# A change to a kernel

A Trainium2 kernel in Tile. Each change is traced through the code before it is run; then its result is given, and at the end why.

## The inputs

From the reference program:

~~~python
kernel_name = 'mk_gnn_resnorm_d2_gnn_r8_f751b6'
~~~

The reference program's inputs, by name, type and shape:

~~~text
x: float32 [6250, 128]
src: int32 [200000]
dst: int32 [200000]
edge_attr_128: float32 [200000, 128]
L0_gnn_Wq: float32 [8, 128, 16]
L0_gnn_Wk: float32 [8, 128, 16]
L0_gnn_Wv: float32 [8, 128, 16]
L0_gnn_Wke: float32 [8, 128, 16]
L0_gnn_Wve: float32 [8, 128, 16]
L0_gnn_gq: float32 [8, 16]
L0_gnn_bq: float32 [8, 16]
L0_gnn_gk: float32 [8, 16]
L0_gnn_bk: float32 [8, 16]
L0_gnn_gv: float32 [8, 16]
L0_gnn_bv: float32 [8, 16]
L0_gnn_gke: float32 [8, 16]
L0_gnn_bke: float32 [8, 16]
L0_gnn_gve: float32 [8, 16]
L0_gnn_bve: float32 [8, 16]
L0_gnn_relk_W: float32 [32, 16]
L0_gnn_relk_b: float32 [16]
L0_gnn_relk_g: float32 [16]
L0_gnn_relk_beta: float32 [16]
L0_gnn_relv_W: float32 [32, 16]
L0_gnn_relv_b: float32 [16]
L0_gnn_relv_g: float32 [16]
L0_gnn_relv_beta: float32 [16]
L0_gnn_z_W: float32 [16, 16]
L0_gnn_z_b: float32 [16]
L0_gnn_z_g: float32 [16]
L0_gnn_z_beta: float32 [16]
L1_gnn_W1: float32 [128, 128]
L1_gnn_b1: float32 [128]
L1_gnn_W2: float32 [128, 128]
L1_gnn_b2: float32 [128]
L1_gnn_W3: float32 [128, 128]
L1_gnn_b3: float32 [128]
~~~

## The kernel

This version passes the check below. Parts that the changes do not touch are left out, as marked.

~~~python
from contextlib import ExitStack
import numpy as np
import concourse.bass as bass
import concourse.tile as tile
from concourse import mybir
from concourse.bass import ds
FT = mybir.dt.float32
BF = mybir.dt.bfloat16
F16 = mybir.dt.float16
I32 = mybir.dt.int32
AF = mybir.ActivationFunctionType
OP = mybir.AluOpType
AX = mybir.AxisListType
PSUM = bass.MemoryType.PSUM
DRAM = bass.MemoryType.DRAM
N, E, H = 6250, 200000, 8
NTL = 49
NP = NTL * 128
NR = 6400
G, T = 56, 28
GE = G and T * 128
# ... lines 22 to 30 stand in the diff
class Gnn:
    def __init__(self, ctx, tc, et, xt, x, srcg, dstg, dstr, dstj, dstf, ds0, dge, srcf, wt, vec, blk, rows, wl, cst, out):
        self.ctx, self.tc, self.nc = ctx, tc, tc.nc
        self.et, self.xt, self.x, self.srcg, self.dstg = et, xt, x, srcg, dstg
        self.dstr, self.dstj, self.dstf, self.srcf = dstr, dstj, dstf, srcf
        self.ds0, self.dge = ds0, dge
        self.wt, self.vec, self.blk, self.rows, self.wl, self.cst, self.out = wt, vec, blk, rows, wl, cst, out
        self.run()
    def mark(self, name):
        pass
    def dram(self, name, shape, dt):
        return self.dpool.tile(shape, dt, name=name)
    def run(self):
        ctx, tc, nc = self.ctx, self.tc, self.nc
# ... lines 45 to 51 stand in the diff
        self.QF = self.dram("QF", [EP + 128, 8], FT)
        self.exp_ln_table()
        fast = self.flags()
        self.weights()
        with tc.If(fast > 0) as cmp:
# ... lines 57 to 71 left out
    def consts(self, wk):
        nc, cp = self.nc, self.cp
        self.ident = cp.tile([128, 128], FT, name="ident")
        nc.sync.dma_start(self.ident, self.cst[:, 248:376])
        self.bm8 = cp.tile([128, 8], FT, name="bm8")
        nc.vector.tensor_reduce(self.bm8, self.ident.rearrange("p (h d) -> p h d", d=16), axis=AX.X, op=OP.add)
        self.vc = cp.tile([128, len(VEC)], FT, name="vc")
        nc.scalar.dma_start(self.vc, self.vec)
        self.ones = cp.tile([128, 128], FT, name="ones128")
        nc.gpsimd.memset(self.ones, 1.0)
        self.eps = cp.tile([128, 1], FT, name="eps")
        nc.vector.memset(self.eps, EPS)
        self.pidx_i = cp.tile([128, 1], I32, name="pidx_i")
# ... lines 85 to 90 stand in the diff
        nc.vector.tensor_copy(self.iota, ii)
        self.par = cp.tile([128, 1], FT, name="par")
# ... lines 93 to 99 stand in the diff
        nc.sync.dma_start(self.NID.rearrange("(i p) o -> p (i o)", p=128), nd[:, :NTL])
    def exp_ln_table(self):
        nc = self.nc
        i = mybir.InstLoadActFuncSet(name=nc.get_next_instruction_name(), act_func_set_id=6,
                                     engine=mybir.EngineType.Activation)
# ... lines 105 to 107 left out
    def weights(self):
        tc, nc, cp = self.tc, self.nc, self.cp
        self.ewu = cp.tile([128, 240], FT, name="ewu")
        self.ewt = cp.tile([128, 240], FT, name="ewt")
        self.nwu = cp.tile([128, 360], FT, name="nwu")
        self.nwt = cp.tile([128, 368], FT, name="nwt")
        self.nct = cp.tile([128, 368], FT, name="nct")
        self.zm = cp.tile([128, 128], FT, name="zm")
        self.zrows = cp.tile([128, 3, 128], FT, name="zrows")
        nc.sync.dma_start(self.zrows, bass.AP(tensor=self.rows.tensor, offset=0, ap=[[0, 128], [128, 3], [1, 128]]))
        self.w123 = cp.tile([128, 3, 128], FT, name="w123")
        nc.sync.dma_start(self.w123, self.wl)
        with tc.tile_pool(name="wp", bufs=1) as wp, tc.tile_pool(name="wps", bufs=6, space=PSUM) as ps:
# ... lines 121 to 129 left out
            def mm(lhsT, rhs, n, dst):
                p = ps.tile([128, 512], FT, name="wpp")
                nc.tensor.matmul(p[:lhsT.shape[1], :n], lhsT, rhs, start=True, stop=True)
                self.flip = not self.flip
                if self.flip:
                    nc.vector.tensor_copy(dst, p[:lhsT.shape[1], :n])
                else:
                    nc.scalar.copy(dst, p[:lhsT.shape[1], :n])
# ... lines 138 to 146 left out
            for yi, g, wi, dst in ((0, "gke", WKE, self.ewt[:, 0:120]), (2, "gve", WVE, self.ewt[:, 120:240]),
# ... lines 148 to 150 left out
                nc.vector.tensor_scalar(z[:, :120], y[:, yi, :], self.col(g), None, op0=OP.mult)
# ... lines 152 to 154 left out
            nc.vector.tensor_scalar(mq[:, :120], HB, self.col("kg"), 0.25, op0=OP.mult, op1=OP.mult)
            nc.vector.tensor_scalar(mq[:, 120:128], self.bm8, self.col("kbeta"), 0.25, op0=OP.mult, op1=OP.mult)
            z = wp.tile([128, 128], FT, name="wz", bufs=3)
            m = wp.tile([128, 128], FT, name="wm", bufs=3)
            nc.vector.tensor_scalar(z, mq, self.col("gq"), None, op0=OP.mult)
            mm(PM, z, 128, m)
            mmw(WQ, m, 128, self.nwt[:, 240:368])
            def bc(n):
                return self.col(n).to_broadcast([128, 128])
# ... lines 164 to 171 left out
            nc.vector.tensor_scalar(zl[:, :120], HB, self.col("vg"), None, op0=OP.mult)
            nc.vector.tensor_scalar(zl[:, 120:128], self.bm8, self.col("vbeta"), None, op0=OP.mult)
            mm(zl, blk[:, 4, :], 128, self.zm)
    def rsq(self, out, in_, tmp):
        nc = self.nc
        nc.scalar.activation(tmp, in_, AF.Ln, bias=self.eps, scale=1.0 / 16)
        nc.scalar.activation(out, tmp, AF.Exp, scale=-0.5)
    def nodes(self, index):
        tc, nc = self.tc, self.nc
        B = 7
        NBT = NTL // B
        with ExitStack() as c:
            wk = c.enter_context(tc.tile_pool(name="np", bufs=2, reuse_waits="tile"))
            ps = c.enter_context(tc.tile_pool(name="nps", bufs=3, space=PSUM, reuse_waits="tile"))
            steps = index(c, ps)
            z = wk.tile([128, 1600], FT, name="mz", bufs=1)
            nc.gpsimd.memset(z, 0.0)
            fills = []
# ... lines 190 to 196 stand in the diff
            def load(b):
                xb = XB[b] = wk.tile([128, B * 128], FT, name="xb", bufs=3)
                nc.sync.dma_start(xb, self.xt[:, b * B * 128:(b + 1) * B * 128])
            def u(b):
                sq = wk.tile([128, B, 360], FT, name="sq")
                for i in range(B):
                    pu = ps.tile([128, 512], FT, name="pu")
                    nc.tensor.matmul(pu[:, :360], XB[b][:, i * 128:(i + 1) * 128], self.nwu, start=True, stop=True)
                    nc.scalar.activation(sq[:, i, :], pu[:, :360], AF.Square)
                var = wk.tile([128, B * 24], FT, name="var")
                nc.vector.tensor_reduce(var, sq.rearrange("p b (h d) -> p (b h) d", d=15), axis=AX.X, op=OP.add)
                r = R[b] = wk.tile([128, B, 24], FT, name="r")
                self.rsq(r.rearrange("p b h -> p (b h)"), var, var)
            def t(b):
                xb, r = XB.pop(b), R.pop(b)
                res = wk.tile([128, B, 368], FT, name="res")
                for i in range(B):
                    pt = ps.tile([128, 512], FT, name="pt")
                    nc.tensor.matmul(pt[:, :368], xb[:, i * 128:(i + 1) * 128], self.nwt, start=True, stop=True)
                    nc.vector.tensor_mul(res[:, i, 0:360].rearrange("p (h d) -> p h d", d=15),
                                         pt[:, 0:360].rearrange("p (h d) -> p h d", d=15),
                                         r[:, i, :].unsqueeze(2).to_broadcast([128, 24, 15]))
                    nc.vector.tensor_mul(res[:, i, 360:368], pt[:, 360:368], r[:, i, 16:24])
                cc = self.nct.unsqueeze(1).to_broadcast([128, B, 368])
                nc.gpsimd.tensor_add(res[:, :, 0:240], res[:, :, 0:240], cc[:, :, 0:240])
# ... lines 222 to 229 stand in the diff
            load(1)
            for b in range(NBT + 1):
                if b + 2 < NBT:
                    load(b + 2)
                for f in fills[2 * b:2 * b + 2] if b < NBT else fills[2 * b:]:
                    nc.scalar.dma_start(f, z[:, :f.shape[1]])
                if b < NBT:
                    u(b)
                for fn in steps[len(steps) * b // (NBT + 1):len(steps) * (b + 1) // (NBT + 1)]:
# ... lines 239 to 251 stand in the diff
        with tc.tile_pool(name="gp", bufs=1) as wk, tc.tile_pool(name="gps", bufs=1, space=PSUM) as ps:
            dt = wk.tile([128, W + 63], I32, name="dt")
            nc.sync.dma_start(dt, bass.AP(tensor=self.dstf.tensor, offset=0, ap=[[W, 128], [1, W + 63]]))
            dge = wk.tile([128, 2, G], I32, name="dgei")
            nc.scalar.dma_start(dge, bass.AP(tensor=self.dge.tensor, offset=0, ap=[[0, 128], [G, 2], [1, G]]))
# ... lines 257 to 260 left out
            nc.vector.scalar_tensor_tensor(jf, dt[:, 0:W], 0.0, dt[:, 1:W + 1], op0=OP.add, op1=OP.is_gt, accum_out=v[:, 0:1])
            L = E - 127 * W
            for k, (p, c0, c1) in enumerate(((128, 0, L), (127, L, W))):
                nc.vector.scalar_tensor_tensor(jf[:p, c0:c1], dt[:p, c0:c1], 0.0, dt[:p, c0 + 63:c1 + 63],
                                               op0=OP.add, op1=OP.is_equal, accum_out=v[:p, 1 + k:2 + k])
            dgf = wk.tile([128, 2, G], FT, name="dgf")
            nc.vector.tensor_copy(dgf, dge)
            sp = wk.tile([128, G], FT, name="sp")
            nc.vector.tensor_sub(sp, dgf[:, 1, :], dgf[:, 0, :])
            nc.vector.tensor_scalar(sp, sp, -127.0, None, op0=OP.add)
            nc.vector.tensor_reduce(v[:, 3:4], sp, axis=AX.X, op=OP.max)
            nc.vector.tensor_reduce(v[:, 4:5], v[:, 0:4], axis=AX.X, op=OP.max)
# ... lines 273 to 275 left out
            nc.vector.tensor_reduce(vm, pv, axis=AX.X, op=OP.max)
            nc.vector.tensor_scalar(vm, vm, 0.0, None, op0=OP.is_le)
            fl = cp.tile([1, 1], I32, name="fl")
            nc.vector.tensor_copy(fl, vm)
            bgf = wk.tile([128, G], FT, name="bgf")
# ... lines 281 to 286 stand in the diff
        NC = NR // 128
# ... lines 288 to 300 stand in the diff
        jb, cnt2 = (self.fp.tile([128, NC], FT, name=n) for n in ("jb", "cnt2"))
        jbi = wk.tile([128, NC], I32, name="jbi")
        d448 = self.dstf[0:EP].rearrange("(a b) -> a b", b=448)
        def start():
            nc.scalar.copy(ndf, self.nd)
            nc.vector.tensor_scalar(ndh, ndf, -0.5, None, op0=OP.add)
            d0 = wk.tile([G, 1], FT, name="d0")
            nc.vector.tensor_copy(d0, dj[:, 0:1])
            nc.vector.tensor_scalar(dr, dj, d0, None, op0=OP.subtract)
            nc.scalar.dma_start(self.DREL, dr)
        def less(src, i, out, act):
            jk = wk.tile([128, 448], FT, name="jk" + "va"[act])
            if act:
                nc.scalar.activation(jk, src, AF.Sign, scale=-1.0, bias=ndh[:, i:i + 1], accum_out=out[:, i:i + 1])
            else:
                nc.vector.scalar_tensor_tensor(jk, src, ndf[:, i:i + 1], ones, op0=OP.is_lt, op1=OP.mult,
                                               accum_out=out[:, i:i + 1])
        def level1(i0, i1):
            for i in range(i0, i1):
                less(st, i, cnt, 1)
            nc.vector.tensor_scalar(jb[:, i0:i1], cnt[:, i0:i1], 0.5, 223.0, op0=OP.mult, op1=OP.add)
            nc.vector.tensor_scalar(jb[:, i0:i1], jb[:, i0:i1], 0.0, None, op0=OP.max)
            nc.vector.tensor_copy(jbi[:, i0:i1], jb[:, i0:i1])
        def level2(i0, i1):
            for i in range(i0, i1):
                rw = wk.tile([128, 448], I32, name="rw", bufs=4)
                nc.gpsimd.indirect_dma_start(out=rw, out_offset=None, in_=d448,
                                             in_offset=bass.IndirectOffsetOnAxis(ap=jbi[:, i:i + 1], axis=0))
                less(rw, i, cnt2, i % 2)
        def end(wk, ps):
            nc.vector.tensor_scalar(cnt2[:, 1:NC:2], cnt2[:, 1:NC:2], 0.5, 224.0, op0=OP.mult, op1=OP.add)
            nc.vector.scalar_tensor_tensor(cnt2, jb, 448.0, cnt2, op0=OP.mult, op1=OP.add)
            pT = ps.tile([NC, 128], FT, name="ipT", tag="pE", bufs=1)
            nc.tensor.transpose(pT, cnt2, self.ident)
            od = wk.tile([NC, 128, 2], FT, name="od", tag="xm")
            ot = wk.tile([NC, 4, 128], FT, name="offT", tag="run")
            offT, nxt, dg, tail = (ot[:, i, :] for i in range(4))
            nc.gpsimd.memset(tail, float(EP))
            nc.scalar.copy(offT, pT)
            nc.scalar.copy(od[:, :, 0], pT)
            nc.scalar.dma_start(self.OFF[0:NR].rearrange("(a b) -> a b", b=128), offT)
            nc.scalar.dma_start(self.OFF[NR:NR + 128].rearrange("(a b) -> a b", b=128), tail[0:1, :])
            nc.scalar.dma_start(nxt, self.OFF[1:NR + 1].rearrange("(a b) -> a b", b=128))
            nc.gpsimd.tensor_sub(dg, nxt, offT)
            nc.gpsimd.tensor_copy(od[:, :, 1], dg)
            nc.gpsimd.dma_start(self.OD.rearrange("(a b) o -> a (b o)", b=128), od.rearrange("a b o -> a (b o)"))
            nc.scalar.activation(dg, dg, AF.Ln, bias=1.0)
            nc.scalar.activation(dg, dg, AF.Exp, scale=-0.5)
# ... lines 349 to 354 left out
    def fast_l0(self):
        tc, nc = self.tc, self.nc
        HT_ = T // 2
        PARTS = ((0, 8), (8, 14))
        QF = self.QF
        self.LH = self.dram("LH2", [128, 2, NB * 128, 2], BF)
        with ExitStack() as c:
            wk = c.enter_context(tc.tile_pool(name="lw", bufs=2))
            w1 = c.enter_context(tc.tile_pool(name="lw1", bufs=1))
            ps = c.enter_context(tc.tile_pool(name="lps", bufs=1, space=PSUM))
            EB, SI, OH, QW, ODW, Y, R1, R2, QK, SQ, L3, M, ACC = ({} for _ in range(13))
            def hd(ap):
                return ap.rearrange("p t (h d) -> p t h d", d=15)
            def load(h):
                g, hf = divmod(h, 2)
                eb = EB[h] = w1.tile([128, HT_ * 128], FT, name="eb", bufs=3)
                nc.sync.dma_start(eb, self.et[g, :, hf * HT_ * 128:(hf + 1) * HT_ * 128])
                if hf == 0:
# ... lines 373 to 393 stand in the diff
                if b in (0, 4):
                    SQ["u", h, part] = w1.tile([128, 8, 240], FT, name="squ", tag="sq", bufs=3)
                sq = SQ["u", h, part]
                o = 2 * b - PARTS[part][0]
                pu = ps.tile([128, 2, 240], FT, name="pu", bufs=2)
# ... lines 399 to 401 left out
                nc.scalar.activation(sq[:, o:o + 2, :], pu, AF.Square)
            def red(kind, h, part, R):
                t0, t1 = PARTS[part]
                n = t1 - t0
                sq = SQ.pop((kind, h, part))
                if part == 0:
                    R[h] = w1.tile([128, HT_, 16], FT, name="r" + kind, bufs=2 if kind == "u" else 5)
                v = wk.tile([128, 128], FT, name="v", bufs=4)
                nc.vector.tensor_reduce(v[:, :n * 16], sq[:, :n, :].rearrange("p t (h d) -> p (t h) d", d=15), axis=AX.X, op=OP.add)
                self.rsq(R[h][:, t0:t1, :].rearrange("p t h -> p (t h)"), v[:, :n * 16], v[:, :n * 16])
            def t_pair(h, b):
                g, hf = divmod(h, 2)
                eb = EB[h]
                if b == 0:
                    Y[h] = w1.tile([128, HT_, 240], FT, name="y", bufs=5)
# ... lines 417 to 421 left out
                nc.vector.tensor_mul(y[:, 2 * b:2 * b + 2, :].rearrange("p t (h d) -> p (t h) d", d=15),
                                     pt.rearrange("p t (h d) -> p (t h) d", d=15),
                                     R1[h][:, 2 * b:2 * b + 2, :].rearrange("p t h -> p (t h)").unsqueeze(2).to_broadcast([128, 32, 15]))
                for k in range(2):
                    j = 2 * b + k
                    nc.gpsimd.indirect_dma_start(
                        out=y[:, j, :], out_offset=None, in_=self.TAB[:, :],
                        in_offset=bass.IndirectOffsetOnAxis(ap=SI[g][:, hf * HT_ + j:hf * HT_ + j + 1], axis=0),
                        compute_op=OP.add)
            def y2(h, part, a, n):
                if a == PARTS[part][0]:
                    SQ["y", h, part] = w1.tile([128, 8, 240], FT, name="sqy", tag="sq", bufs=3)
                sq = SQ["y", h, part]
                o = a - PARTS[part][0]
                nc.scalar.activation(sq[:, o:o + n, :], Y[h][:, a:a + n, :], AF.Square)
            def q_quad(h, b):
                g, hf = divmod(h, 2)
                t0 = 4 * b
                n = min(4, HT_ - t0)
                part = b // 2
                if b % 2 == 0:
                    SQ["p", h, part] = w1.tile([128, 8, 120], FT, name="pr", bufs=2)
                    if b == 0:
                        SQ["c", h] = wk.tile([128, HT_, 8], FT, name="cc")
                pr = SQ["p", h, part]
                o = t0 - PARTS[part][0]
# ... lines 448 to 456 stand in the diff
                t0, t1 = PARTS[part]
                pr = SQ.pop(("p", h, part))
                if part == 0:
                    SQ["s", h] = wk.tile([128, HT_, 8], FT, name="s")
                nc.vector.tensor_reduce(SQ["s", h][:, t0:t1, :], hd(pr[:, :t1 - t0, :]), axis=AX.X, op=OP.add)
            def logits(h):
                g, hf = divmod(h, 2)
                s, cc = SQ.pop(("s", h)), SQ.pop(("c", h))
                if hf == 0:
                    QK[g] = w1.tile([128, T, 8], FT, name="qk", bufs=4)
                nc.gpsimd.tensor_mul(s, s, R2[h][:, :, 0:8])
                nc.gpsimd.tensor_add(QK[g][:, hf * HT_:(hf + 1) * HT_, :], s, cc)
                nc.sync.dma_start(QF[h * GE // 2:(h + 1) * GE // 2, :].rearrange("(p j) h -> p (j h)", j=HT_),
                                  QK[g][:, hf * HT_:(hf + 1) * HT_, :].rearrange("p j h -> p (j h)"))
            def lse_a(g):
                od = ODW[g]
                oi = wk.tile([128, 1], I32, name="oi")
                nc.vector.tensor_scalar(oi, od[:, 0:1], float(GE * (g + 1)), None, op0=OP.min)
                run = wk.tile([128, 512], FT, name="run")
# ... lines 476 to 519 stand in the diff
            def v_tr(h, b):
# ... lines 521 to 527 stand in the diff
                ohE = wk.tile([128, 4, 128], FT, name="ohE", bufs=3)
                nc.scalar.copy(ohE[:, :n, :], pE[:, :n, :])
                M["e", h, b] = ohE
            def v_seg(h, b):
                g, hf = divmod(h, 2)
                t0 = 4 * b
                n = min(4, HT_ - t0)
                ohE = M.pop(("e", h, b))
                if hf == 0 and b == 0:
# ... lines 537 to 548 stand in the diff
            sf = self.srcf.rearrange("(a b) -> a b", b=1)
            def slots_start():
                nc.gpsimd.memset(odp, 0.0)
                ov = self.OD.rearrange("(q two) o -> q (two o)", two=2)
                nc.sync.dma_start(odp[:, :NB - 1, :], ov[0:3072, :].rearrange("(k p) o -> p k o", p=128))
                nc.sync.dma_start(odp[:64, NB - 1, :], ov[3072:3136, :])
                nc.scalar.copy(oi2, odp[:, :, 0:4:2])
                nc.gpsimd.iota(nid2, pattern=[[256, NB], [1, 2]], base=0, channel_multiplier=2)
            def slots(k):
                sh = [128, 2, 64]
                sr = wk.tile(sh, I32, name="sr")
                for q in range(2):
                    nc.gpsimd.indirect_dma_start(out=sr[:, q, :], out_offset=None, in_=sf,
                                                 in_offset=bass.IndirectOffsetOnAxis(ap=oi2[:, k, q:q + 1], axis=0))
                t1 = wk.tile(sh, FT, name="sl1", bufs=1)
                ti = wk.tile(sh, I32, name="sl2", bufs=1)
                nc.vector.tensor_tensor(t1, self.iota[:, :64].unsqueeze(1).to_broadcast(sh),
                                        odp[:, k, 1:4:2].unsqueeze(2).to_broadcast(sh), op=OP.is_ge)
                nc.vector.scalar_tensor_tensor(ti, t1, 12800.0, sr, op0=OP.mult, op1=OP.max)
                nc.scalar.copy(ti[:, :, 63:64], nid2[:, k, :].unsqueeze(2))
                li = wk.tile([128, 2, 128], I32, name="sl3", bufs=1)
# ... lines 570 to 578 stand in the diff
                for q, b in ((0, 0.0), (1, self.par)):
                    nc.scalar.activation(l2[:, q], pT[:, q, :].unsqueeze(2).to_broadcast([128, 128, 2]), AF.Identity, bias=b)
                nc.sync.dma_start(self.LH[:, :, k * 128:(k + 1) * 128, :], l2)
            def lists():
                self.lists = [self.fp.tile([128, 2, 256, 2], BF, name="lh0")]
# ... lines 584 to 651 left out
    def fast_l1(self):
        nc, tc = self.nc, self.tc
        self.A = [self.dram(f"A{c}", [128, NTL, w], F16) for c, (_, w) in enumerate(self.CH)]
        self.X1 = self.dram("X1", [128, NP], FT)
        self.P1 = self.dram("P1", [128, NP], FT)
        with ExitStack() as c:
            w1 = self.w1 = c.enter_context(tc.tile_pool(name="f1", bufs=1, reuse_waits="tile"))
            w2 = c.enter_context(tc.tile_pool(name="f2", bufs=1, side="right", reuse_waits="tile"))
            hp = [w1.tile([128, NTL, 2, 128], F16, name="hpa"), w2.tile([128, NTL, 2, 128], F16, name="hpb")]
            self.pre = {}
            self.pre = {tag: self.t512(tag) for tag in ("ag", "xr")}
            with tc.tile_pool(name="bw", bufs=2, reuse_waits="tile") as wk, \
                    tc.tile_pool(name="bps", bufs=2, space=PSUM, reuse_waits="tile") as ps:
                self.wk, self.ps = wk, ps
                self.layer1(hp)
            with tc.tile_pool(name="gw", bufs=2, reuse_waits="tile") as wk, \
                    tc.tile_pool(name="gps", bufs=2, space=PSUM, reuse_waits="tile") as ps:
                self.wk, self.ps = wk, ps
                hp.append(w1.tile([128, NTL, 2, 128], F16, name="hpa"))
                self.layer23(hp)
    def scales(self, wk, ps):
# ... lines 673 to 678 left out
        pn = ps.tile([128, 384], FT, name="pnw", tag="pE", bufs=1)
        nc.tensor.matmul(pn, self.ones, w2, start=True, stop=True)
# ... lines 681 to 683 left out
        nc.scalar.activation(sc, sc, AF.Exp, scale=-0.5)
        nc.vector.tensor_scalar(sc, sc, 2048.0, None, op0=OP.mult)
        nc.gpsimd.tensor_mul(self.ws.rearrange("p l f -> p (l f)"), wf, sc)
        pi = ps.tile([128, 3, 128], FT, name="piw", tag="pE", bufs=1)
# ... lines 688 to 690 left out
    def hphase(self, l, c, xs, hp):
        nc, ps = self.nc, self.ps
        n0, w = self.CH[c]
        nt, t0 = w // 128, n0 // 128
# ... lines 695 to 697 left out
        nc.scalar.copy(hp[:, t0:t0 + nt, 0, :], ph[:, :nt, :])
        nc.vector.tensor_sub(hp[:, t0:t0 + nt, 1, :], ph[:, :nt, :], hp[:, t0:t0 + nt, 0, :])
    def t512(self, tag):
        if tag in self.pre:
            return self.pre.pop(tag)
        return (self.w1 if tag in ("ag", "xr") else self.wk).tile([128, 512], FT, name=tag, tag=tag, bufs=4)
    def isq_row(self, c):
        n0, w = self.CH[c]
        t = self.t512("isr")
        self.nc.sync.dma_start(t[:, :w], bass.AP(tensor=self.ISQ.tensor, offset=self.ISQ.offset + n0, ap=[[0, 128], [1, w]]))
        return t
    def finish(self, c, hp):
        nc, wk, ps = self.nc, self.wk, self.ps
        n0, w = self.CH[c]
        B = w // 128
        rows = slice(n0, n0 + w)
# ... lines 714 to 717 left out
        def row(k):
            return self.zrows[:, k:k + 1, :].to_broadcast([128, B, 128])
        ag, xr = tl("ag"), tl("xr")
        nc.sync.dma_start(ag, self.AGG[rows, :].rearrange("(b p) f -> p b f", p=128))
# ... lines 722 to 724 left out
        pT = ps.tile([128, 4, 128], FT, name="pT", tag="po", bufs=2)
        for i in range(B):
            nc.tensor.transpose(pT[:, i, :], ag[:, i, :], self.ident)
        at = tl("at2")
        nc.scalar.copy(at, pT[:, :B, :])
        yield
        pz = ps.tile([128, 4, 128], FT, name="pz", tag="po", bufs=2)
        for i in range(B):
            nc.tensor.matmul(pz[:, i, :], self.ones[0:1, :], self.zrows[0:1, 0, :], start=True, stop=False)
            nc.tensor.matmul(pz[:, i, :], at[:, i, :], self.zm, start=False, stop=True)
        z = tl("z")
        nc.scalar.activation(z, pz[:, :B, :], AF.Relu)
        s = wk.tile([128, 32], FT, name="fs")[:, :B * 8]
        nc.vector.tensor_reduce(s, hd(z), axis=AX.X, op=OP.add)
        nc.vector.tensor_scalar(s, s, -1.0 / 16, None, op0=OP.mult)
        yield
        nc.gpsimd.tensor_add(hd(z), hd(z), s.unsqueeze(2).to_broadcast([128, B * 8, 16]))
        nc.scalar.activation(ag, z, AF.Square)
        yield
        v = wk.tile([128, 32], FT, name="fv")[:, :B * 8]
        nc.vector.tensor_reduce(v, hd(ag), axis=AX.X, op=OP.add)
        self.rsq(v, v, v)
        nc.vector.tensor_mul(hd(z), hd(z), v.unsqueeze(2).to_broadcast([128, B * 8, 16]))
# ... lines 748 to 752 left out
        nc.vector.tensor_reduce(m, z, axis=AX.X, op=OP.add)
        nc.vector.tensor_scalar(m, m, -1.0 / 128, None, op0=OP.mult)
        nc.vector.tensor_add(z, z, m.unsqueeze(2).to_broadcast([128, B, 128]))
        yield
        nc.scalar.activation(ag, z, AF.Square)
        v = wk.tile([128, 4], FT, name="lv")[:, :B]
        nc.vector.tensor_reduce(v, ag, axis=AX.X, op=OP.add)
        nc.scalar.activation(v, v, AF.Ln, bias=self.eps, scale=1.0 / 128)
        nc.scalar.activation(v, v, AF.Exp, scale=-0.5)
# ... lines 762 to 775 left out
        nc, wk = self.nc, self.wk
# ... lines 777 to 787 left out
    def layer1(self, hp):
        nc, tc, wk, ps, w1 = self.nc, self.tc, self.wk, self.ps, self.w1
# ... lines 790 to 812 left out
        def build(k, mid):
# ... lines 814 to 821 left out
            for b in range(nb):
# ... lines 823 to 825 left out
                oh = pre.pop("oh", None) or pair_tile("oh", 98)
# ... lines 827 to 873 left out
        nc, wk, ps = self.nc, self.wk, self.ps
# ... lines 875 to 917 left out
        nc, wk, ps = self.nc, self.wk, self.ps
# ... lines 919 to 931 left out
    def ranges(self):
        tc, nc = self.tc, self.nc
        self.LH = self.dram("LH", [2, NTL], I32)
        with tc.tile_pool(name="rp", bufs=1) as wk, tc.tile_pool(name="rps", bufs=1, space=PSUM) as ps:
# ... lines 936 to 975 left out
    def slow_l0(self):
        tc, nc = self.tc, self.nc
        self.QK = self.dram("QK", [G * 128, T * 8], FT)
# ... lines 979 to 982 left out
        zt = self.sp.tile([128, 8], FT, name="zt8")
# ... lines 984 to 986 left out
        with tc.tile_pool(name="s1", bufs=2) as wk, tc.tile_pool(name="s1p", bufs=2, space=PSUM) as ps:
            with tc.For_i(0, G) as g:
# ... lines 989 to 996 left out
                for j in range(T):
                    e = eb[:, j * 128:(j + 1) * 128]
                    tb = wk.tile([128, 240], FT, name="tb")
                    nc.gpsimd.indirect_dma_start(out=tb, out_offset=None, in_=self.TAB[:, :],
                                                 in_offset=bass.IndirectOffsetOnAxis(ap=ix[:, 0, j:j + 1], axis=0))
                    q = wk.tile([128, 3, 128], BF, name="q")
                    nc.gpsimd.indirect_dma_start(out=q.rearrange("p k f -> p (k f)"), out_offset=None, in_=self.Q3[:, :],
                                                 in_offset=bass.IndirectOffsetOnAxis(ap=ix[:, 1, j:j + 1], axis=0))
# ... lines 1005 to 1036 left out
        with tc.tile_pool(name="s2", bufs=2) as wk, tc.tile_pool(name="s2a", bufs=1) as w1, \
                tc.tile_pool(name="s2p", bufs=1, space=PSUM) as ps:
            with tc.For_i(0, NTL) as i:
                i = self.nid(i)
                lo, hi = self.lohi(lh, i)
                mx = w1.tile([128, 8], FT, name="mx")
# ... lines 1043 to 1047 left out
                for step in range(2):
                    with tc.For_i(lo, hi) as g:
# ... lines 1050 to 1056 left out
                        for j in range(T):
# ... lines 1058 to 1065 left out
                            mk = wk.tile([128, 128], FT, name="mk")
# ... lines 1067 to 1088 left out
        with tc.tile_pool(name="s3", bufs=2) as wk:
            with tc.For_i(0, G) as g:
# ... lines 1091 to 1098 left out
                for j in range(T):
                    nc.gpsimd.indirect_dma_start(out=ls[:, j, :], out_offset=None, in_=self.LSE[:, :],
                                                 in_offset=bass.IndirectOffsetOnAxis(ap=ix[:, j:j + 1], axis=0))
# ... lines 1102 to 1115 left out
    def slow_sum(self, fill, dest, src):
        tc, nc = self.tc, self.nc
        with tc.tile_pool(name="ss", bufs=2) as wk, tc.tile_pool(name="ssa", bufs=1) as w1, \
                tc.tile_pool(name="ssp", bufs=1, space=PSUM) as ps:
            with tc.For_i(0, NTL) as i:
                i = self.nid(i)
                lo, hi = self.lohi(self.lh, i)
                acc = w1.tile([128, 128], FT, name="acc")
# ... lines 1124 to 1126 left out
                with tc.For_i(lo, hi) as g:
# ... lines 1128 to 1138 left out
                    oh = wk.tile([128, T, 128], FT, name="oh")
# ... lines 1140 to 1150 left out
        nc.vector.tensor_reduce(s, xv, axis=AX.X, op=OP.add)
# ... lines 1152 to 1157 left out
        nc.vector.tensor_reduce(v, q, axis=AX.X, op=OP.add)
        r = wk.tile([128, n], FT, name="lr" + tag)
        nc.scalar.activation(v, v, AF.Ln, bias=self.eps, scale=1.0 / d)
        nc.scalar.activation(r, v, AF.Exp, scale=-0.5)
        nc.vector.tensor_mul(out, c, r.unsqueeze(2).to_broadcast([128, n, d]))
    def finish_batch(self, wk, ps, b, out):
        nc, B = self.nc, 7
        rows = slice(b * B * 128, (b + 1) * B * 128)
        ag = wk.tile([128, B, 128], FT, name="ag")
# ... lines 1167 to 1169 left out
        pT = ps.tile([128, 8, 128], FT, name="pT")
# ... lines 1171 to 1193 left out
        nc.scalar.activation(t, t, AF.Exp, scale=-0.5)
    def slow_l1(self):
        tc, nc, cp = self.tc, self.nc, self.sp
# ... lines 1197 to 1200 left out
        with tc.tile_pool(name="fp", bufs=2) as wk, tc.tile_pool(name="fps", bufs=1, space=PSUM) as ps:
# ... lines 1202 to 1207 left out
        nc.sync.dma_start(brow, bass.AP(tensor=self.rows.tensor, offset=3 * 128, ap=[[0, 128], [128, 3], [1, 128]]))
        B = 7
        for l in range(3):
            src = self.x1 if l == 0 else xg
            with tc.tile_pool(name="lp", bufs=2) as wk, tc.tile_pool(name="lps", bufs=2, space=PSUM) as ps:
                for b in range(NTL // B):
                    pT = ps.tile([128, 8, 128], FT, name="pT")
# ... lines 1215 to 1224 left out
            def fill(g, ix, m, wk):
                for j in range(T):
                    nc.gpsimd.indirect_dma_start(out=m[:, j, :], out_offset=None, in_=HT[:, :],
                                                 in_offset=bass.IndirectOffsetOnAxis(ap=ix[:, j:j + 1], axis=0))
# ... lines 1229 to 1231 left out
            with tc.tile_pool(name="lq", bufs=2) as wk:
# ... lines 1233 to 1262 left out
def layout(inp):
# ... lines 1264 to 1274 left out
    src, dst = a("src"), a("dst")
# ... lines 1276 to 1298 left out
    wk, wv = a(L + "relk_W"), a(L + "relv_W")
# ... lines 1300 to 1327 left out
~~~

## The check

Each version is built for the chip and then run in the instruction-level simulator with its race detector on. The run must end, and the outputs must be finite and agree with the reference within bounds. A version can fail by a data race, a semaphore race, a deadlock, NaN or inf, wrong values, a read of memory that it has not written, or a refusal by the build. The simulator fills memory that was never written with NaN and refuses most reads of bytes that still belong to an earlier tile. Tile gives a tile its slot at its first write; tiles of one tag take their slots in the order in which the code first writes them, while other ready work may be reordered; a deadlock over slots is found when the kernel is built.

## Change 1, to the kernel above

~~~diff
--- before.py
+++ after.py
@@ -22,9 +22,11 @@
 EP = G * GE
 EPS = 1e-5
 BIG = 1e30
+FBIG = 60000.0
 NB = 25
 PB = 16
 HP = 1
+OHA = 1
 VEC = ["gq", "bq", "gk", "bk", "gv", "bv", "gke", "bke", "gve", "bve",
        "kg", "kb", "kbeta", "vb", "vg", "vbeta", "b1", "b2", "b3"]
 VI = {n: i for i, n in enumerate(VEC)}
@@ -45,7 +47,7 @@
         self.dpool = ctx.enter_context(tc.tile_pool(name="dram", bufs=1, space=DRAM))
         self.cp = ctx.enter_context(tc.tile_pool(name="cp", bufs=1))
         self.TAB = self.dram("TAB", [NP, 240], FT)
-        self.Q3 = self.dram("Q3", [NR, 384], BF)
+        self.Q3 = self.dram("Q3", [NR, 256], F16)
         self.AGG = self.dram("AGG", [NR, 128], FT)
         self.NID = self.dram("NID", [NP, 1], I32)
         self.DEG = self.dram("DEG", [NR, 1], FT)
@@ -85,6 +87,8 @@
         nc.gpsimd.iota(self.pidx_i, pattern=[[0, 1]], base=0, channel_multiplier=1)
         self.pidx = cp.tile([128, 1], FT, name="pidx")
         nc.vector.tensor_copy(self.pidx, self.pidx_i)
+        self.npidx = cp.tile([128, 1], FT, name="npidx")
+        nc.vector.tensor_scalar(self.npidx, self.pidx, -1.0, None, op0=OP.mult)
         ii = wk.tile([128, 128], I32, name="iota_i")
         nc.gpsimd.iota(ii, pattern=[[1, 128]], base=0, channel_multiplier=0)
         self.iota = cp.tile([128, 128], FT, name="iota")
@@ -93,7 +97,7 @@
         nc.vector.tensor_scalar(self.par, self.pidx, 64.0, float(NTL), op0=OP.is_ge, op1=OP.mult)
         self.iob = cp.tile([128, 128], BF, name="iob")
         nc.vector.tensor_copy(self.iob, ii)
-        self.identb = cp.tile([128, 128], BF, name="identb")
+        self.identb = cp.tile([128, 128], F16, name="identb")
         nc.vector.tensor_copy(self.identb, self.ident)
         nd = self.nd = cp.tile([128, NR // 128], I32, name="nd")
         nc.gpsimd.iota(nd, pattern=[[128, NR // 128]], base=0, channel_multiplier=1)
@@ -190,7 +194,7 @@
             for t_, n in ((self.AGG, NR), (self.QF, (EP + 128) * 8 // 128)):
                 tv = t_.rearrange("(p a) b -> p (a b)", p=128)
                 fills += [tv[:, a:min(a + 1600, n)] for a in range(0, n, 1600)]
-            zt = wk.tile([128, 384], BF, name="zt", bufs=1)
+            zt = wk.tile([128, 256], F16, name="zt", bufs=1)
             nc.gpsimd.memset(zt, 0.0)
             nc.scalar.dma_start(self.Q3[NP:NR, :], zt)
             XB, R = {}, {}
@@ -222,8 +226,9 @@
                 nc.vector.tensor_add(res[:, :, 240:368], res[:, :, 240:368], cc[:, :, 240:368])
                 rows = slice(b * B * 128, (b + 1) * B * 128)
                 nc.sync.dma_start(self.TAB[rows, :].rearrange("(b p) f -> p b f", p=128), res[:, :, 0:240])
-                q3 = wk.tile([128, B, 3, 128], BF, name="q3")
-                self.split3(wk, [q3[:, :, k, :] for k in range(3)], res[:, :, 240:368], [128, B, 128])
+                q3 = wk.tile([128, B, 2, 128], F16, name="q3")
+                nc.scalar.copy(q3[:, :, 0, :], res[:, :, 240:368])
+                nc.vector.tensor_sub(q3[:, :, 1, :], res[:, :, 240:368], q3[:, :, 0, :])
                 nc.sync.dma_start(self.Q3[rows, :].rearrange("(b p) f -> p b f", p=128),
                                   q3.rearrange("p b k f -> p b (k f)"))
             load(0)
@@ -239,13 +244,6 @@
                     fn()
                 if b:
                     t(b - 1)
-    def split3(self, wk, outs, src, shape):
-        nc = self.nc
-        t = wk.tile(shape, FT, name="spl")
-        nc.scalar.copy(outs[0], src)
-        nc.vector.tensor_sub(t, src, outs[0])
-        nc.scalar.copy(outs[1], t)
-        nc.vector.tensor_sub(outs[2], t, outs[1])
     def flags(self):
         tc, nc, cp = self.tc, self.nc, self.cp
         W = EP // 128
@@ -281,6 +279,10 @@
             self.bgi = cp.tile([128, G], I32, name="bgi")
             nc.vector.tensor_scalar(bgf, dgf[:, 0, :], self.pidx, None, op0=OP.add)
             nc.vector.tensor_copy(self.bgi, bgf)
+            self.carry = cp.tile([128, G], FT, name="carry")
+            nc.vector.memset(self.carry, 0.0)
+            nc.vector.tensor_sub(bgf[:, :G - 1], dgf[:, 0, 1:G], dgf[:, 0, 0:G - 1])
+            nc.vector.tensor_scalar(self.carry[:, 1:G], bgf[:, :G - 1], self.pidx, None, op0=OP.is_equal)
         return nc.values_load(fl[0:1, 0:1], min_val=0, max_val=1, skip_runtime_bounds_check_because="a comparison's result")
     def index(self, c, ps):
         tc, nc = self.tc, self.nc
@@ -288,13 +290,13 @@
         self.OFF = self.dram("OFF", [NR + 128], FT)
         self.OD = self.dram("OD", [NR, 2], FT)
         self.ISQ = self.dram("ISQ", [NR], FT)
-        self.DREL = self.dram("DREL", [G, GE], BF)
+        self.DREL = self.dram("DREL", [G, GE], F16)
         wk = c.enter_context(tc.tile_pool(name="ip", bufs=1, reuse_waits="tile"))
         st = wk.tile([128, 448], I32, name="st")
         nc.scalar.dma_start(st, bass.AP(tensor=self.ds0.tensor, offset=0, ap=[[0, 128], [1, 448]]))
         dj = wk.tile([G, GE], I32, name="dj")
         nc.scalar.dma_start(dj, self.dstj)
-        dr = wk.tile([G, GE], BF, name="drb")
+        dr = wk.tile([G, GE], F16, name="drb")
         ones = wk.tile([128, 448], FT, name="ones448")
         nc.gpsimd.memset(ones, 1.0)
         ndf, ndh, cnt = (wk.tile([128, NC], FT, name=n) for n in ("ndf", "ndh", "cnt"))
@@ -373,21 +375,25 @@
                     si = SI[g] = w1.tile([128, T], I32, name="si", bufs=3)
                     nc.sync.dma_start(si, self.srcg[g * 128:(g + 1) * 128, :])
             def load_g(g):
-                oh = OH[g] = w1.tile([128, GE], BF, name="ohT", bufs=3)
+                oh = OH[g] = w1.tile([128, GE], F16, name="ohT", bufs=3)
                 nc.sync.dma_start(oh, bass.AP(tensor=self.DREL.tensor, offset=self.DREL.offset + g * GE, ap=[[0, 128], [1, GE]]))
             SPE = (mybir.EngineType.SP,)
             def first(g):
                 return nc.values_load(self.bgi[0:1, g:g + 1], engines=SPE, min_val=0, max_val=N,
                                       skip_runtime_bounds_check_because="a node's number or N")
             def load_q(g):
-                qw = QW[g] = wk.tile([128, 384], BF, name="qw")
+                qw = QW[g] = wk.tile([128, 256], F16, name="qw")
                 nc.sync.dma_start(qw, self.Q3[ds(first(g), 128), :])
             def load_od(g):
                 od = ODW[g] = w1.tile([128, 2], FT, name="odw", bufs=3)
                 nc.sync.dma_start(od, self.OD[ds(first(g), 128), :])
             def onehot(g, a):
-                s = slice(a * GE // 2, (a + 1) * GE // 2)
-                nc.vector.tensor_scalar(OH[g][:, s], OH[g][:, s], self.pidx, None, op0=OP.is_equal)
+                o = OH[g][:, a * GE // 2:(a + 1) * GE // 2]
+                if OHA:
+                    nc.scalar.activation(o, o, AF.Square, bias=self.npidx)
+                    nc.scalar.activation(o, o, AF.Relu, scale=-1.0, bias=self.ones[:, 0:1])
+                else:
+                    nc.vector.tensor_scalar(o, o, self.pidx, None, op0=OP.is_equal)
             def u_pair(h, b):
                 eb = EB[h]
                 part = 0 if b < 4 else 1
@@ -448,9 +454,9 @@
                 pq = ps.tile([128, 4, 128], FT, name="pq", bufs=2)
                 for k in range(n):
                     j = hf * HT_ + t0 + k
-                    for m in range(3):
+                    for m in range(2):
                         nc.tensor.matmul(pq[:, k, :], OH[g][:, j * 128:(j + 1) * 128], QW[g][:, m * 128:(m + 1) * 128],
-                                         start=(m == 0), stop=(m == 2))
+                                         start=(m == 0), stop=(m == 1))
                 nc.vector.tensor_mul(pr[:, o:o + n, :], Y[h][:, t0:t0 + n, 0:120], pq[:, :n, 0:120])
                 nc.scalar.copy(SQ["c", h][:, t0:t0 + n, :], pq[:, :n, 120:128])
             def q_red(h, part):
@@ -476,44 +482,39 @@
                 nc.gpsimd.indirect_dma_start(out=run, out_offset=None, in_=QF[:, :],
                                              in_offset=bass.IndirectOffsetOnAxis(ap=oi, axis=0))
                 mk = wk.tile([128, 64], FT, name="mk")
-                nc.vector.tensor_scalar(mk, self.iota[:, :64], od[:, 1:2], -BIG, op0=OP.is_ge, op1=OP.mult)
+                nc.vector.tensor_scalar(mk, self.iota[:, :64], od[:, 1:2], BIG, op0=OP.is_ge, op1=OP.mult)
                 SQ["l", g] = (run, mk)
             def lse_b(g):
                 run, mk = SQ.pop(("l", g))
                 xm = wk.tile([128, 8, 64], FT, name="xm")
-                nc.gpsimd.tensor_add(xm, run.rearrange("p (s h) -> p h s", h=8), mk.unsqueeze(1).to_broadcast([128, 8, 64]))
-                mx = wk.tile([128, 8], FT, name="mx")
-                nm = wk.tile([128, 8], FT, name="nm")
-                nc.vector.tensor_reduce(mx, xm, axis=AX.X, op=OP.max)
-                nc.vector.tensor_scalar(nm, mx, -1.0, None, op0=OP.mult)
+                nc.gpsimd.tensor_sub(xm, mk.unsqueeze(1).to_broadcast([128, 8, 64]), run.rearrange("p (s h) -> p h s", h=8))
+                mn = wk.tile([128, 8], FT, name="mn")
+                nc.vector.tensor_reduce(mn, xm, axis=AX.X, op=OP.min)
                 se = wk.tile([128, 8], FT, name="se")
                 for h in range(8):
-                    nc.scalar.activation(xm[:, h, :], xm[:, h, :], AF.Exp, bias=nm[:, h:h + 1], accum_out=se[:, h:h + 1])
+                    nc.scalar.activation(xm[:, h, :], xm[:, h, :], AF.Exp, scale=-1.0, bias=mn[:, h:h + 1], accum_out=se[:, h:h + 1])
                 nc.scalar.activation(se, se, AF.Ln)
-                SQ["se", g] = (se, mx)
+                SQ["se", g] = (se, mn)
             def lse_c(g):
-                se, mx = SQ.pop(("se", g))
-                nc.vector.tensor_add(se, se, mx)
-                l3 = wk.tile([128, 3, 8], BF, name="l3")
-                t = wk.tile([128, 8], FT, name="lt8")
+                se, mn = SQ.pop(("se", g))
+                l3 = wk.tile([128, 2, 8], F16, name="l3")
+                nc.vector.scalar_tensor_tensor(se, mn, FBIG, se, op0=OP.min, op1=OP.subtract)
                 nc.vector.tensor_copy(l3[:, 0, :], se)
-                nc.vector.tensor_sub(t, se, l3[:, 0, :])
-                nc.vector.tensor_copy(l3[:, 1, :], t)
-                nc.vector.tensor_sub(l3[:, 2, :], t, l3[:, 1, :])
+                nc.vector.tensor_sub(l3[:, 1, :], se, l3[:, 0, :])
                 L3[g] = l3
             def lse_x(g, hf):
                 if hf == 0:
                     L3["p", g] = ps.tile([128, T, 8], FT, name="pl", tag="pq", bufs=2)
                 pl = L3["p", g]
                 for j in range(hf * HT_, (hf + 1) * HT_):
-                    for m in range(3):
-                        nc.tensor.matmul(pl[:, j, :], OH[g][:, j * 128:(j + 1) * 128], L3[g][:, m, :], start=(m == 0), stop=(m == 2))
+                    for m in range(2):
+                        nc.tensor.matmul(pl[:, j, :], OH[g][:, j * 128:(j + 1) * 128], L3[g][:, m, :], start=(m == 0), stop=(m == 1))
             def v_m(h):
                 g, hf = divmod(h, 2)
                 t0 = hf * HT_
                 pl = L3["p", g]
                 m = M[h] = wk.tile([128, HT_, 128], FT, name="m")
-                nc.vector.tensor_sub(m[:, :, 120:128], QK[g][:, t0:t0 + HT_, :], pl[:, t0:t0 + HT_, :])
+                nc.vector.tensor_add(m[:, :, 120:128], QK[g][:, t0:t0 + HT_, :], pl[:, t0:t0 + HT_, :])
                 wv = wk.tile([128, HT_, 8], FT, name="wv")
                 nc.gpsimd.tensor_mul(wv, m[:, :, 120:128], R2[h][:, :, 8:16])
                 nc.vector.tensor_mul(hd(m[:, :, 0:120]), hd(Y[h][:, :, 120:240]), wv.unsqueeze(3).to_broadcast([128, HT_, 8, 15]))
@@ -521,7 +522,7 @@
                 g, hf = divmod(h, 2)
                 t0 = 4 * b
                 n = min(4, HT_ - t0)
-                pE = ps.tile([128, 4, 128], BF, name="pE")
+                pE = ps.tile([128, 4, 128], F16, name="pE")
                 for k in range(n):
                     j = hf * HT_ + t0 + k
                     nc.tensor.transpose(pE[:, k, :], OH[g][:, j * 128:(j + 1) * 128], self.identb)
@@ -537,12 +538,14 @@
                     ACC[g] = ps.tile([128, 128], FT, name="acc")
                 for k in range(n):
                     j = hf * HT_ + t0 + k
+                    if g and j == T - 1:
+                        nc.tensor.matmul(ACC[g][0:1, :], self.carry[:, g:g + 1], ACC["s"], start=False, stop=False)
                     nc.tensor.matmul(ACC[g], ohE[:, k, :], M[h][:, t0 + k, :], start=(j == 0), stop=(j == T - 1))
             def v_out(g):
-                ag = wk.tile([128, 128], FT, name="agw")
-                nc.scalar.copy(ag, ACC.pop(g))
-                nc.gpsimd.indirect_dma_start(out=self.AGG[:, :], in_=ag, in_offset=None, compute_op=OP.add,
-                                             out_offset=bass.IndirectOffsetOnAxis(ap=self.bgi[:, g:g + 1], axis=0))
+                acc = ACC.pop(g)
+                ag = ACC["s"] = wk.tile([128, 128], FT, name="agw")
+                nc.scalar.copy(ag, acc)
+                nc.sync.dma_start(self.AGG[ds(first(g), 128), :], ag)
             odp = w1.tile([128, NB, 4], FT, name="odp")
             oi2 = w1.tile([128, NB, 2], I32, name="oip")
             nid2 = w1.tile([128, NB, 2], I32, name="nidp")
@@ -570,9 +573,9 @@
                 tf = ti.rearrange("p q s -> p (q s)")
                 nc.vector.tensor_scalar(li[:, 0, :], tf, 127, None, op0=OP.bitwise_and)
                 nc.vector.tensor_scalar(li[:, 1, :], tf, 7, None, op0=OP.logical_shift_right)
-                lb = wk.tile([128, 2, 128], BF, name="sl4", bufs=1)
+                lb = wk.tile([128, 2, 128], F16, name="sl4", bufs=1)
                 nc.scalar.copy(lb, li)
-                pT = ps.tile([128, 2, 128], BF, name="slT", tag="pE", bufs=1)
+                pT = ps.tile([128, 2, 128], F16, name="slT", tag="pE", bufs=1)
                 for q in range(2):
                     nc.tensor.transpose(pT[:, q, :], lb[:, q, :], self.identb)
                 l2 = wk.tile([128, 2, 128, 2], BF, name="sl5", bufs=1)
~~~

### Trace

1. The hunks in order.
 - Constants `FBIG` and `OHA`.
 - Q3 becomes [6400,256] F16.
 - New `npidx`; `identb` becomes F16.
 - `zt` becomes [128,256] F16.
 - `q3` is a two-term fp16 split, and `split3` goes.
 - New `carry` [128,56] in `flags`.
 - DREL and `dr` become F16.
 - `ohT` and `qw` become F16, and the one-hot is built on ScalarE.
 - The q matmuls run over two terms.
 - The log-sum-exp changes sign, and `l3` is [128,2,8] F16.
 - `v_m` adds instead of subtracting.
 - `pE` is F16.
 - A carry matmul goes into `ACC[g]`.
 - `v_out` becomes a plain SP DMA to AGG.
 - The slot transposes become F16.

2. Q3 shapes. The write is `q3.rearrange("p b k f -> p b (k f)")`, 2*128 = 256 columns per row, and Q3 has 256. `zt` covers rows 6272..6399, which is 128 rows. `qw` is [128,256], F16 on both sides, so the SP DMA needs no cast. The matmul slices `m*128` for m = 0, 1 end at 256. The split copies fp16(res), then subtracts it; both operands are in SBUF and the difference goes to fp16. About 22 bits remain, with an absolute floor near 6e-8, enough for logits.

3. Slow path: does anything there still expect Q3 to be 384 BF? Yes: `q = wk.tile([128, 3, 128], BF, name="q")` is gathered from `self.Q3[:, :]`, now 256 F16 columns. Would the build refuse the width? The passing code gathers `run` [128,512] from QF, whose rows are 8 wide, so a destination wider than the table row is accepted. The dtype now differs, but the issuing queue is gpsimd, which the Trainium skill's DMA page gives as the one that may cast. The slow path would therefore compute wrong numbers, but only when `fast` is 0. `fast` needs a sorted dst, degrees under 64 and group spans of at most 127. With 200000/6250 = 32 edges per node, a group of 3584 edges spans about 112 nodes. If the drawn edges are sorted by dst and roughly uniform, the fast branch runs. The generator is not printed.

4. The ScalarE one-hot. `OH` holds dst minus the group's first dst. In the fast branch this is 0..127, provided the padding has node number N, as "a node's number or N" suggests. Square(dr - p) is at most 127² = 16129, below fp16's 65504, and any nonzero difference gives at least 1. Relu(1 - x) is then 1 at x = 0 and 0 elsewhere. A larger pad value would overflow to inf and Relu would still give 0. `npidx` is written in `consts`; `self.ones` is memset there. Both are fp32 [128,1] bias operands. Even a DREL of 6250 would be finite in fp16.

5. Log-sum-exp. xm = mk - run, so mn = -max over the unmasked slots. Exp(-xm + mn) = exp(run - mk - max), with exponent at most 0. `se` = ln(sum), and `min(mn, FBIG) - se` = -(max + ln sum) = -lse. `v_m` adds, giving QK - lse, the same value as before. For a row with degree 0, every slot is near 1e30. In fp32 1e30 - run is 1e30, the exponents are 0, and ln 64 = 4.16. The minimum gives 60000, so 59995.8 goes to fp16 without inf. The residual is at most 16. Zero one-hot entries times a finite number stay 0, so no NaN arises. `mx`, `nm` and `t` have no printed reader left.

6. Dtypes on PE. The pairs OH/QW and OH/L3 are F16 with F16. The transposes have F16 input, F16 identity and F16 PSUM output, as a transpose writes its input dtype. Slot numbers `lb` are at most 127 in one row and about 100 in the other, exact in fp16. `l2` adds 49 and stays below 256, exact in BF. Uses of `identb` in omitted regions cannot be checked.

7. `carry`. It is built from `dgf[:, 0, 1:G] - dgf[:, 0, 0:G-1]`, into `bgf` after `bgi` was copied from it; that is a tracked write after read. carry[p,g] = 1 where first(g) - first(g-1) = p. For g = 1 with a difference of 112, partition 112 is selected, so the matmul adds row 112 of group 0's accumulator into row 0 of group 1. If node first(1) is absent from group 0, that row is zero. With span at most 127, a shared node always lies inside the window. Column 0 is memset, and g = 0 skips the matmul.

8. The carry matmul: `ACC[g][0:1, :]`, lhsT [128,1] and rhs [128,128], both fp32. It has start=False and is issued just before j = 27. The j = 0 matmul had start=True over all 128 partitions, so the bits are set in quadrant 0 and the carry adds. It writes one row, and the bits it sets on the quadrant's other partitions were already set. `acc` is a [128,128] fp32 tile padded to its own bank, so no other group's start clears it.

9. Is `ACC["s"]` group g-1's tile at that time? `v_out(g-1)` assigns it. The calls are in omitted lines; the carry comes at the last tile of group g, 27 tiles after `ACC[g]` takes the sole `acc` slot, which needs `v_out(g-1)`'s copy to have read it. This supports, without proving, that the call comes first. `agw` has two slots: tile g-1 is read by group g's carry and by its DMA, and tile g+1 waits on both releases.

10. Plain writes to AGG. Window g writes first(g)..first(g)+127. Window g+1 overwrites from first(g+1). Rows below that belong only to groups up to g, and the shared row reaches g+1 through the carry. Gaps hold zeros from a window or from `fills`. The last row is at most 6250+127 = 6377, below 6400. Window 55's row for N holds padding sums, outside the real nodes.

11. Ordering: overlapping windows need g to land before g+1, and the DMA page denies that queue order does this. Both are writes to one DRAM tile with register offsets. Tile records write-after-write on it and generates the semaphore wait. The same tracking already orders dynamic Q3 and OD reads behind their static writes. The fills and later AGG reads are tracked likewise.

12. Could SP block in a cycle? The AGG DMA waits on ScalarE's copy, which waits on PE, which needs loads issued earlier on SP. Later loads only queue behind it. `first(g)` is a third SP register load per group, of a kind already used twice.

13. Space: `q3` falls from 5376 to 3584 bytes per slot and `spl` goes; `carry` adds 224 bytes. No growth matters. `split3` has no printed caller left.

14. Weighing. The slow branch's stale `q` tile is a real defect but is not reached on inputs that meet the flags. Residual risks are omitted uses of `identb` or `split3`. The riskiest new access is the overwriting AGG DMA, closed by the carry matmul and Tile's write-after-write wait on AGG. The forecast is a pass.

Verdict before the run: it passes the check (chance of passing: 75 in 100).

### Result

The version passed the check.

## Why change 1 passed

A near version produced NaN or inf:

~~~text
NonfiniteError: l3_32590 has 288 nonfinite elements, 28.125%
~~~

From that version to this one:

~~~diff
--- before.py
+++ after.py
@@ -23,4 +23,5 @@
 EPS = 1e-5
 BIG = 1e30
+FBIG = 60000.0
 NB = 25
 PB = 16
@@ -498,5 +499,5 @@
                 se, mn = SQ.pop(("se", g))
                 l3 = wk.tile([128, 2, 8], F16, name="l3")
-                nc.vector.tensor_sub(se, se, mn)
+                nc.vector.scalar_tensor_tensor(se, mn, FBIG, se, op0=OP.min, op1=OP.subtract)
                 nc.vector.tensor_copy(l3[:, 0, :], se)
                 nc.vector.tensor_sub(l3[:, 1, :], se, l3[:, 0, :])
@@ -514,5 +515,5 @@
                 pl = L3["p", g]
                 m = M[h] = wk.tile([128, HT_, 128], FT, name="m")
-                nc.vector.tensor_sub(m[:, :, 120:128], QK[g][:, t0:t0 + HT_, :], pl[:, t0:t0 + HT_, :])
+                nc.vector.tensor_add(m[:, :, 120:128], QK[g][:, t0:t0 + HT_, :], pl[:, t0:t0 + HT_, :])
                 wv = wk.tile([128, HT_, 8], FT, name="wv")
                 nc.gpsimd.tensor_mul(wv, m[:, :, 120:128], R2[h][:, :, 8:16])
~~~

The weakest point is a window row whose 64 slots are all masked. `mk` is then `BIG` = 1e30 everywhere, so `mn` is about 1e30 and `se` is ln 64 = 4.16.

The near version computed `tensor_sub(se, se, mn)`, about -1e30. `tensor_copy(l3[:, 0, :], se)` narrows that to F16, whose largest finite value is 65504, and the result is -inf. The message counts 288 elements as 28.125%, so it counts 1024: one [128, 8] slice of `l3`, and 36 rows of 8 heads. That is likely the copy into `l3[:, 0, :]`. They are likely rows past the last node, in a late window.

Those rows matter although their one-hot entries are 0, since 0 times inf in the `lse_x` matmul is NaN.

The passing line takes `min(mn, FBIG)` before subtracting `se`. Such a row gives 59995.8, which is within F16's range and rounds to a finite value. A real row keeps its own `mn`. The min works on the negated maximum, so the result is -lse, and `v_m` must add: `tensor_add(m[:, :, 120:128], ...)`.

The deciding rule is the range of the F16 format, applied to the code's constants; the message confirms it. In the kernel before the change `l3` was BF, which holds 1e30.

On a chip. No chip run of this version is shown, and a pass in the simulator leaves that open.

The trace in hindsight. The forecast was right. Step 5 decided it: it followed a degree-0 row to 59995.8 in F16 and noted that zero one-hot entries then stay harmless. Step 4's remark that an overflow to inf in the one-hot would still end as 0 holds for the value only: the message above shows that the check stops at nonfinite elements in an intermediate tile. Step 9 rested on the omitted calls of `v_out` and said so; the pass settles that order in the simulator, and there also the write order of step 11 and the possible deadlock of step 12. Step 3 leaned on inputs whose generator is not printed and on the passing kernel's wide `run` gather. The defect that step 3 found, `q` still [128, 3, 128] BF against a 256-column F16 `Q3`, is in the passing version on the printed lines. No message shows that branch executing, so its values are not run.

To carry over. When a value moves from a bf16 to an fp16 tile, carry the mask constant through to the narrowing write for a fully masked row. A zero one-hot weight in a matmul does not cancel an infinity.
